# A change to a kernel

A Trainium2 kernel in raw Bass. Each change is traced through the code before it is run; then its result is given, and at the end why.

## The reference

~~~python
import numpy as np
import jax
import jax.numpy as jnp
def _softmax(x, axis=-1):
    return jax.nn.softmax(x, axis=axis)
def _gelu(x):
    return jax.nn.gelu(x, approximate=True)
def _silu(x):
    return jax.nn.silu(x)
def _sigmoid(x):
    return jax.nn.sigmoid(x)
def _layernorm(x, axis=-1, eps=1e-05):
    m = jnp.mean(x, axis=axis, keepdims=True)
    v = jnp.var(x, axis=axis, keepdims=True)
    return (x - m) / jnp.sqrt(v + eps)
def _scatter_add(tgt, idx, src, axis=0):
    return tgt.at[idx].add(src)
def _segment_sum(src, seg, n):
    return jax.ops.segment_sum(src, seg, n)
kernel_name = 'mk_cond_resid_d1_seqx_r4_7cbe75'
def setup_inputs(seed: int=0):
    np.random.seed(seed)
    _w = jnp.asarray
    def _rec_inputs():
        import jax
        import jax.numpy as jnp
        _rk = jax.random.key(seed)
        x = 7.22e-05 + 1 * jax.random.normal(jax.random.fold_in(_rk, 1), (32, 256, 256), jnp.float32)
        _lenS = 256 - jax.random.randint(jax.random.fold_in(_rk, 7), (32,), 0, max(1, 256 // 4) + 1, jnp.int32)
        _lenS2 = 256 - jax.random.randint(jax.random.fold_in(_rk, 8), (32,), 0, max(1, 256 // 4) + 1, jnp.int32)
        cond_8 = jax.random.uniform(jax.random.fold_in(_rk, 11), (32, 8), jnp.float32, 0.0, 0.999837)
        return (x, cond_8)
    x, cond_8 = _rec_inputs()
    def _L0_cond_setup():
        import jax, jax.numpy as jnp
        import numpy as np
        key = jax.random.key(seed)
        k1, k2, k3, k4, k5 = jax.random.split(key, 5)
        B, N, T, O, G = (32, 64, 256, 256, 8)
        x = jax.random.normal(k1, (B, N, T), dtype=jnp.float32)
        y = jax.random.uniform(k2, (B, G), dtype=jnp.float32)
        weight = jax.random.normal(k3, (G, O, T), dtype=jnp.float32) * (1.0 / np.sqrt(T))
        mask = jax.random.uniform(k4, (O, T), dtype=jnp.float32)
        bias = jax.random.normal(k5, (O,), dtype=jnp.float32)
        return {'x': x, 'y': y, 'weight': weight, 'mask': mask, 'bias': bias}
    _L0_cond_all = _L0_cond_setup()
    _L0_cond_in = {k: v for k, v in _L0_cond_all.items() if k in ('weight', 'mask', 'bias')}
    del _L0_cond_all
    return {'x': x, 'cond_8': cond_8, 'L0_cond_weight': _L0_cond_in['weight'], 'L0_cond_mask': _L0_cond_in['mask'], 'L0_cond_bias': _L0_cond_in['bias']}
def reference(x, cond_8, L0_cond_weight, L0_cond_mask, L0_cond_bias):
    import jax
    import jax.numpy as jnp
    def _L0_cond_ref(x, y, weight, mask, bias):
        import jax, jax.numpy as jnp
        import numpy as np
        masked_w = weight * mask[None, :, :]
        w_bot = jnp.einsum('bg,got->bot', y, masked_w)
        return jnp.einsum('bnt,bot->bno', x, w_bot) + bias
    x = x + _L0_cond_ref(x, cond_8, L0_cond_weight, L0_cond_mask, L0_cond_bias)
    return x
_drawn_inputs = setup_inputs
def setup_inputs(seed=0):
    import zlib
    import numpy as np
    out = dict(_drawn_inputs(seed))
    spreads = {}
    factors = {}
    for name, (base, spread) in spreads.items():
        noise = np.random.default_rng([zlib.crc32(name.encode()), seed]).standard_normal(out[name].shape)
        drawn = base * np.exp(spread * noise) if base else spread * noise
        out[name] = jnp.asarray(drawn.astype(out[name].dtype))
    for name, factor in factors.items():
        out[name] = (out[name] * factor).astype(out[name].dtype)
    return out
~~~

## The kernel

This version passes the check below.

~~~python
from contextlib import ExitStack
import concourse.bass as bass
from concourse import mybir
P = 128
F32 = mybir.dt.float32
F32R = mybir.dt.float32r
BF16 = mybir.dt.bfloat16
ALU = mybir.AluOpType
ACT = mybir.ActivationFunctionType
AX_X = mybir.AxisListType.X
AX_XY = mybir.AxisListType.XY
BANK = 512
TILES = 4
ROWS = P // TILES
XS = 8
OS = 4
TS = 4
WS = 4
QU = 4
WARM = 2
def conditional_residual(nc, x, cond, weight, mask, bias, out):
    B, N, T = x.shape
    G, O, _ = weight.shape
    R = P // G
    RT = R // TILES
    KC = T // P
    J = N // P
    PAIRS = B // 2
    CHUNKS = O // (R * QU)
    UNITS = CHUNKS * KC
    PAIR = 2 * J * T
    RUNS = UNITS * TILES * QU
    SPAN = O // CHUNKS
    assert O == N == T and QU * B * R == 2 * PAIR == 4 * BANK and J * O == BANK
    assert QU * T == PAIR and CHUNKS == OS == TILES == 4 and RUNS * 2 * RT == PAIR == 2 * KC * O
    assert KC == 2 and SPAN * 2 == P and QU * RT * 2 == ROWS and QU * B * RT == BANK
    x_dram = x.rearrange("(i b) (p j) t -> i p b (j t)", b=2, j=J)
    out_dram = out.rearrange("(i b) (p j) o -> i p b (j o)", b=2, j=J)
    weight_dram = weight.rearrange("g (c r q) t -> c r g (q t)", r=R, q=QU)
    mask_dram = mask.rearrange("(c r q) t -> c r (q t)", r=R, q=QU)
    with ExitStack() as ctx:
        def sb(name, shape, dt=F32):
            return ctx.enter_context(nc.sbuf_tensor(name, shape, dt))
        def psum(name, shape):
            return ctx.enter_context(nc.psum_tensor(name, shape, F32))
        def sem(name):
            return ctx.enter_context(nc.semaphore(name))
        w_raw = sb("w_raw", [P, RUNS, B, RT])
        w_hi = sb("w_hi", [P, WS, 2, KC * O], F32R)
        w_lo = sb("w_lo", [P, WS, 2, KC * O], F32R)
        weights = sb("weights", [P, CHUNKS, PAIR])
        y = sb("y", [P, B, RT])
        x_ring = sb("x_ring", [P, XS, PAIR])
        out_ring = sb("out_ring", [P, OS, PAIR])
        xt_hi = sb("xt_hi", [P, TS, KC, 2, J, P], F32R)
        xt_lo = sb("xt_lo", [P, TS, KC, 2, J, P], F32R)
        bias_rows = sb("bias_rows", [P, O])
        bias_wide = sb("bias_wide", [P, 2 * J, O])
        ident = sb("ident", [P, P])
        one_at = sb("one_at", [P, SPAN + P], BF16)
        one_of = sb("one_of", [P, QU, B, RT], BF16)
        firsts = sb("firsts", [P, ROWS])
        cond_rows = sb("cond_rows", [B, G])
        cond_wide = sb("cond_wide", [B, R, G])
        diag = sb("diag", [P, RT])
        slots = psum("slots", [P, 4, PAIR])
        def transposes(i):
            return slots[:, 2 * (i % 2) + 1, :]
        def products(i):
            return slots[:, 2 * (i % 2), :]
        yt_psum = slots[:, 3, 0:B]
        cond_loaded = sem("cond_loaded")
        bias_loaded = sem("bias_loaded")
        bias_widened = sem("bias_widened")
        ident_zeroed = sem("ident_zeroed")
        ident_ready = sem("ident_ready")
        firsts_ready = sem("firsts_ready")
        one_zeroed = sem("one_zeroed")
        one_ready = sem("one_ready")
        cond_widened = sem("cond_widened")
        yt_ready = sem("yt_ready")
        diag_ready = sem("diag_ready")
        y_ready = sem("y_ready")
        first_loaded = [sem(f"first_loaded{h}") for h in range(2)]
        chunk_loaded = [sem(f"chunk_loaded{c}") for c in range(1, CHUNKS)]
        masked_by_dve = sem("masked_by_dve")
        masked_by_pool = sem("masked_by_pool")
        unit_ready = sem("unit_ready")
        raw_by_act = sem("raw_by_act")
        raw_by_dve = sem("raw_by_dve")
        w_hi_ready = sem("w_hi_ready")
        w_lo_first = sem("w_lo_first")
        w_lo_ready = sem("w_lo_ready")
        x_loaded = [sem(f"x_loaded{s}") for s in range(XS)]
        stored = [sem(f"stored{s}") for s in range(OS)]
        transposed = sem("transposed")
        xt_hi_ready = sem("xt_hi_ready")
        xt_lo_ready = sem("xt_lo_ready")
        products_ready = sem("products_ready")
        half_ready = sem("half_ready")
        half_done = sem("half_done")
        evacuated = sem("evacuated")
        block = ctx.enter_context(nc.Block())
        HALF = PAIR // 2
        def raw_slot(u, s):
            flat = w_raw[:].rearrange("p m b r -> p (m b r)")
            return flat[:, (2 * u + s) * PAIR:(2 * u + s + 1) * PAIR]
        def parts(i):
            high, low = (w[:, i % WS].rearrange("p b (m r) -> p m b r", r=RT) for w in (w_hi, w_lo))
            return w_raw[:, :, 2 * i:2 * i + 2, :], high, low
        @block.sync
        def _(sp):
            def load_pair(i):
                sp.dma_start(x_ring[:, i % XS, :].rearrange("p (b f) -> p b f", b=2),
                             x_dram[i]).then_inc(x_loaded[i % XS], 16)
            sp.dma_start(cond_rows[:], cond).then_inc(cond_loaded, 16)
            for h in range(2):
                cols = slice(h * HALF, (h + 1) * HALF)
                sp.dma_start(weights[:, 0, cols], weight_dram[0, :, :, cols]).then_inc(first_loaded[h], 16)
            for c in range(1, CHUNKS):
                sp.dma_start(weights[:, c, :], weight_dram[c]).then_inc(chunk_loaded[c - 1], 16)
            load_pair(0)
            load_pair(1)
            sp.dma_start(bias_rows[:], bias.rearrange("(a o) -> a o", a=1).broadcast_to([P, O])).then_inc(bias_loaded, 16)
            for i in range(2, XS):
                load_pair(i)
            for i in range(XS, PAIRS):
                sp.wait_ge(transposed, i - XS + 1)
                load_pair(i)
            for s in range(OS):
                sp.wait_ge(stored[s], 16 * (PAIRS // OS + (s == OS - 1)))
        @block.gpsimd
        def _(pool):
            nc.gpsimd.memset(ident[:], 0.0).then_inc(ident_zeroed, 1)
            pool.wait_ge(ident_zeroed, 1)
            nc.gpsimd.affine_select(out=ident[:], in_=ident[:], compare_op=ALU.not_equal, fill=1.0, base=0,
                                    pattern=[[-1, P]], channel_multiplier=1).then_inc(ident_ready, 1)
            nc.gpsimd.memset(one_at[:], 0.0).then_inc(one_zeroed, 1)
            pool.wait_ge(ident_ready, 1)
            pool.wait_ge(one_zeroed, 1)
            nc.gpsimd.tensor_copy(
                one_at[:, SPAN:2 * SPAN].rearrange("p (i r q) -> p i r q", i=TILES, q=QU),
                ident[:].rearrange("p (i f) -> p i f", i=TILES)[:, :, 0:QU * RT].rearrange("p i (q r) -> p i r q", r=RT),
            ).then_inc(one_ready, 1)
            pool.wait_ge(firsts_ready, 1)
            nc.gpsimd.tensor_copy(
                one_of[:], firsts[:, 0:QU * RT].rearrange("p (q r) -> p q r", r=RT).unsqueeze(2).broadcast_to([P, QU, B, RT]),
            ).then_inc(one_ready, 1)
            pool.wait_ge(chunk_loaded[1], 32)
            nc.gpsimd.tensor_tensor(weights[:, 2, :], weights[:, 2, :], out_ring[:, 2, :],
                                    ALU.mult).then_inc(masked_by_pool, 1)
            pool.wait_ge(bias_loaded, 16)
            nc.gpsimd.tensor_copy(bias_wide[:], bias_rows[:].unsqueeze(1).broadcast_to([P, 2 * J, O])
                                  ).then_inc(bias_widened, 1)
            for i in range(1, PAIRS):
                pool.wait_ge(w_hi_ready, i + 1)
                raw, high, low = parts(i)
                nc.gpsimd.tensor_tensor(low, raw, high.bitcast(F32), ALU.subtract).then_inc(w_lo_ready, 1)
        @block.tensor
        def _(pe):
            def transpose_pair(i):
                if i < 2:
                    pe.wait_ge(raw_by_dve, UNITS - 1 + i)
                else:
                    pe.wait_ge(xt_lo_ready, i - 1)
                pe.wait_ge(x_loaded[i % XS], 16 * (i // XS + 1))
                src = x_ring[:, i % XS, :].rearrange("p (b j t) -> p b j t", b=2, j=J)
                dst = transposes(i).rearrange("p (k b j n) -> p k b j n", k=KC, b=2, j=J)
                for k in range(KC):
                    for b in range(2):
                        for j in range(J):
                            last = nc.tensor.transpose(dst[:, k, b, j, :], src[:, b, j, k * P:(k + 1) * P], ident[:])
                last.then_inc(transposed, 1)
            def weigh_unit(u):
                c, k = u // KC, u % KC
                whole = slots[:, 2 * (u % 2):2 * (u % 2) + 2, :].rearrange("p s f -> p (s f)")
                diagonal = k == c * KC // CHUNKS
                if u >= 2:
                    pe.wait_ge(raw_by_act, u - 1)
                    pe.wait_ge(raw_by_dve, u - 1)
                if k == 0:
                    if c == 0:
                        pe.wait_ge(masked_by_dve, 2)
                    elif c == 1:
                        pe.wait_ge(masked_by_dve, 3)
                    elif c == 2:
                        pe.wait_ge(masked_by_pool, 1)
                    else:
                        pe.wait_ge(masked_by_dve, 4)
                if diagonal:
                    if u == 0:
                        pe.wait_ge(one_ready, 2)
                    at = SPAN * (1 - c % 2)
                    for i in range(TILES):
                        rows = slice(i * ROWS, (i + 1) * ROWS)
                        nc.tensor.matmul(whole[:, i * BANK:(i + 1) * BANK], one_at[rows, at:at + P],
                                         one_of[rows].rearrange("p q b r -> p (q b r)"), start=True, stop=False)
                for q in range(QU):
                    for i in range(TILES):
                        rows = slice(i * ROWS, (i + 1) * ROWS)
                        at = (i * QU + q) * B * RT
                        last = nc.tensor.matmul(whole[:, at:at + B * RT],
                                                weights[rows, c, q * T + k * P:q * T + (k + 1) * P],
                                                y[rows].rearrange("p b r -> p (b r)"), start=not diagonal,
                                                stop=not diagonal or q == QU - 1)
                        if q == QU - 1 and i % 2 == 1:
                            last.then_inc(unit_ready, 1)
            def multiply_pair(i):
                pe.wait_ge(xt_lo_ready, i + 1)
                if i == 0:
                    pe.wait_ge(w_lo_first, 1)
                else:
                    pe.wait_ge(w_lo_ready, i)
                if i >= 2:
                    pe.wait_ge(evacuated, i - 1)
                for b in range(2):
                    for j in range(J):
                        dst = products(i)[:, (b * J + j) * O:(b * J + j + 1) * O]
                        for k in range(KC):
                            high, low = xt_hi[:, i % TS, k, b, j, :], xt_lo[:, i % TS, k, b, j, :]
                            wh, wl = (w[:, i % WS, b].rearrange("p (c k f) -> p k c f", k=KC, f=SPAN)[:, k]
                                      for w in (w_hi, w_lo))
                            nc.tensor.matmul(dst, high, wh, start=(k == 0), stop=False)
                            nc.tensor.matmul(dst, high, wl, start=False, stop=False)
                            last = nc.tensor.matmul(dst, low, wh, start=False, stop=(k == KC - 1))
                    if b == 0 and i == PAIRS - 1:
                        last.then_inc(half_ready, 1)
                last.then_inc(products_ready, 1)
            pe.wait_ge(ident_ready, 1)
            pe.wait_ge(cond_widened, 1)
            nc.tensor.transpose(yt_psum, cond_wide[:].rearrange("b r g -> b (r g)"),
                                ident[0:B, 0:B]).then_inc(yt_ready, 1)
            for _ in range(WARM):
                nc.tensor.matmul(slots[:, 0, 0:P], ident[:], ident[:], start=True, stop=True)
            pe.wait_ge(y_ready, 1)
            for u in range(UNITS):
                weigh_unit(u)
            transpose_pair(0)
            transpose_pair(1)
            multiply_pair(0)
            transpose_pair(2)
            transpose_pair(3)
            for i in range(1, PAIRS):
                multiply_pair(i)
                if i + 3 < PAIRS:
                    transpose_pair(i + 3)
        @block.scalar
        def _(act):
            for h in range(2):
                cols = slice(h * HALF, (h + 1) * HALF)
                act.dma_start(out_ring[:, 0, cols], mask_dram[0, :, cols].unsqueeze(1).broadcast_to([R, G, HALF])
                              ).then_inc(first_loaded[h], 16)
            for c in range(1, CHUNKS):
                act.dma_start(out_ring[:, c, :], mask_dram[c].unsqueeze(1).broadcast_to([R, G, PAIR])
                              ).then_inc(chunk_loaded[c - 1], 16)
            def high_pair(i):
                act.wait_ge(transposed, i + 1)
                if i >= TS:
                    act.wait_ge(products_ready, i - TS + 1)
                nc.scalar.copy(xt_hi[:, i % TS].rearrange("p k b j n -> p (k b j n)"),
                               transposes(i)).then_inc(xt_hi_ready, 1)
            def high_weights(i):
                if i == 0:
                    act.wait_ge(raw_by_act, UNITS)
                    act.wait_ge(raw_by_dve, UNITS)
                if i >= WS:
                    act.wait_ge(products_ready, i - WS + 1)
                raw, high, _ = parts(i)
                nc.scalar.copy(high, raw).then_inc(w_hi_ready, 1)
            def store_pair(i):
                act.wait_ge(evacuated, i + 1)
                act.dma_start(out_dram[i], out_ring[:, i % OS, :].rearrange("p (b f) -> p b f", b=2)
                              ).then_inc(stored[i % OS], 16)
            for u in range(UNITS):
                act.wait_ge(unit_ready, 2 * u + 1)
                nc.scalar.copy(raw_slot(u, 0), slots[:, 2 * (u % 2), :]).then_inc(raw_by_act, 1)
            high_pair(0)
            high_weights(0)
            high_pair(1)
            high_weights(1)
            high_weights(2)
            for i in range(PAIRS - 1):
                if i == 0:
                    high_pair(2)
                if i + 3 < PAIRS:
                    high_pair(i + 3)
                    high_weights(i + 3)
                store_pair(i)
            for b, (done, count) in enumerate(((half_done, 1), (evacuated, PAIRS))):
                act.wait_ge(done, count)
                act.dma_start(out_dram[PAIRS - 1, :, b, :], out_ring[:, OS - 1, b * J * O:(b + 1) * J * O]
                              ).then_inc(stored[OS - 1], 16)
        @block.vector
        def _(dve):
            dve.wait_ge(cond_loaded, 16)
            nc.vector.tensor_copy(cond_wide[:], cond_rows[:].unsqueeze(1).broadcast_to([B, R, G])).then_inc(cond_widened, 1)
            dve.wait_ge(ident_ready, 1)
            nc.vector.tensor_reduce(diag[:], ident[:].rearrange("p (i r g) -> p r i g", i=TILES, r=RT), axis=AX_XY,
                                    op=ALU.add).then_inc(diag_ready, 1)
            nc.vector.tensor_reduce(firsts[:], ident[:].rearrange("p (i f) -> p f i", i=TILES), axis=AX_X,
                                    op=ALU.add).then_inc(firsts_ready, 1)
            dve.wait_ge(diag_ready, 1)
            dve.wait_ge(yt_ready, 1)
            nc.vector.tensor_tensor(y[:], yt_psum.unsqueeze(2).broadcast_to([P, B, RT]),
                                    diag[:].unsqueeze(1).broadcast_to([P, B, RT]), ALU.mult).then_inc(y_ready, 1)
            for h in range(2):
                dve.wait_ge(first_loaded[h], 32)
                cols = slice(h * HALF, (h + 1) * HALF)
                nc.vector.tensor_tensor(weights[:, 0, cols], weights[:, 0, cols], out_ring[:, 0, cols],
                                        ALU.mult).then_inc(masked_by_dve, 1)
            def mask_chunk(c):
                dve.wait_ge(chunk_loaded[c - 1], 32)
                nc.vector.tensor_tensor(weights[:, c, :], weights[:, c, :], out_ring[:, c, :],
                                        ALU.mult).then_inc(masked_by_dve, 1)
            def low_pair(i):
                dve.wait_ge(xt_hi_ready, i + 1)
                high, low = (xt[:, i % TS].rearrange("p k b j n -> p (k b j n)") for xt in (xt_hi, xt_lo))
                nc.vector.tensor_tensor(low, transposes(i), high.bitcast(F32),
                                        ALU.subtract).then_inc(xt_lo_ready, 1)
            def finish(i, lo, hi, done):
                cols = slice(lo * J * O, hi * J * O)
                if i >= OS:
                    dve.wait_ge(stored[i % OS], 16 * (i // OS))
                result = out_ring[:, i % OS, cols].rearrange("p (a r q) -> p a r q", r=RT, q=QU)
                offset = bias_wide[:].rearrange("p a o -> p (a o)")[:, cols].rearrange("p (a r q) -> p a r q", r=RT, q=QU)
                nc.vector.tensor_tensor(result, products(i)[:, cols].rearrange("p (a q r) -> p a r q", r=RT, q=QU),
                                        offset, ALU.add).then_inc(done, 1)
            for u in range(UNITS):
                if u == 1:
                    mask_chunk(1)
                if u == 4:
                    mask_chunk(3)
                dve.wait_ge(unit_ready, 2 * u + 2)
                nc.vector.tensor_copy(raw_slot(u, 1), slots[:, 2 * (u % 2) + 1, :]).then_inc(raw_by_dve, 1)
            low_pair(0)
            dve.wait_ge(w_hi_ready, 1)
            raw, high, low = parts(0)
            nc.vector.tensor_tensor(low, raw, high.bitcast(F32), ALU.subtract).then_inc(w_lo_first, 1)
            low_pair(1)
            dve.wait_ge(bias_widened, 1)
            dve.wait_ge(masked_by_pool, 1)
            for i in range(PAIRS - 1):
                dve.wait_ge(products_ready, i + 1)
                finish(i, 0, 2, evacuated)
                if i == 0:
                    low_pair(2)
                if i + 3 < PAIRS:
                    low_pair(i + 3)
            dve.wait_ge(half_ready, 1)
            finish(PAIRS - 1, 0, 1, half_done)
            dve.wait_ge(products_ready, PAIRS)
            finish(PAIRS - 1, 1, 2, evacuated)
_INS = ["x", "cond_8", "L0_cond_weight", "L0_cond_mask", "L0_cond_bias"]
def kernel(**inputs):
    import numpy as np
    import concourse.bacc as bacc
    from concourse.bass_utils import run_bass_kernel_spmd
    nc = bacc.Bacc("TRN2", target_bir_lowering=False, num_devices=1)
    arrays, args = {}, []
    for name in _INS:
        a = np.ascontiguousarray(inputs[name])
        arrays[f"in_{name}"] = a
        args.append(nc.dram_tensor(f"in_{name}", a.shape, mybir.dt.from_np(a.dtype), kind="ExternalInput").ap())
    shape = inputs["x"].shape
    out = nc.dram_tensor("out", shape, F32, kind="ExternalOutput").ap()
    conditional_residual(nc, *args, out)
    result = run_bass_kernel_spmd(nc, [arrays], core_ids=[0])
    return result.results[0]["out"]
~~~

## The check

Each version is built for the chip and then run in the instruction-level simulator with its race detector on. The run must end, and the outputs must be finite and agree with the reference within bounds. A version can fail by a data race, a semaphore race, a deadlock, NaN or inf, wrong values, a read of memory that it has not written, or a refusal by the build. The simulator fills memory that was never written with NaN and refuses most reads of bytes that still belong to an earlier tile. The race detector takes semaphore waits and drains, with what follows from them, as order. Queue order serves between TensorE's matmuls and transposes, except in the row-tile case below; on another engine it does not order a compute instruction's write after an earlier compute instruction's read, whatever the distance. It also counts as data races, when nothing orders them, two engines on one PSUM bank and 32-partition quadrant, reads included; two matmuls from different row tiles of one tiling mode into one bank and quadrant; and two Pool instructions in which different Q7 cores both read or both write the same 16 partitions, the cores being counted from each operand's start partition. A wait on an engine's compute instruction covers its earlier compute instructions. Most reads of SBUF or PSUM bytes last written under another tensor's name are refused, padding included.

## Change 1, to the kernel above

~~~diff
--- before.py
+++ after.py
@@ -8,36 +8,36 @@
 ALU = mybir.AluOpType
 ACT = mybir.ActivationFunctionType
 AX_X = mybir.AxisListType.X
-AX_XY = mybir.AxisListType.XY
+B, N, T, O, G = 32, 256, 256, 256, 8
 BANK = 512
 TILES = 4
 ROWS = P // TILES
+RT = ROWS // G
+R = TILES * RT
+QU = 4
+KC = T // P
+HO = O // P
+SPAN = R * QU
+CHUNKS = O // SPAN
+UNITS = CHUNKS * KC
+PAIRS = B // 2
+PAIR = 2 * N * KC
+HALF = PAIR // 2
+RUNS = KC * CHUNKS * TILES * QU
+BY_SPREAD = 2
 XS = 8
 OS = 4
 TS = 4
 WS = 4
-QU = 4
-WARM = 2
-def conditional_residual(nc, x, cond, weight, mask, bias, out):
-    B, N, T = x.shape
-    G, O, _ = weight.shape
-    R = P // G
-    RT = R // TILES
-    KC = T // P
-    J = N // P
-    PAIRS = B // 2
-    CHUNKS = O // (R * QU)
-    UNITS = CHUNKS * KC
-    PAIR = 2 * J * T
-    RUNS = UNITS * TILES * QU
-    SPAN = O // CHUNKS
-    assert O == N == T and QU * B * R == 2 * PAIR == 4 * BANK and J * O == BANK
-    assert QU * T == PAIR and CHUNKS == OS == TILES == 4 and RUNS * 2 * RT == PAIR == 2 * KC * O
-    assert KC == 2 and SPAN * 2 == P and QU * RT * 2 == ROWS and QU * B * RT == BANK
-    x_dram = x.rearrange("(i b) (p j) t -> i p b (j t)", b=2, j=J)
-    out_dram = out.rearrange("(i b) (p j) o -> i p b (j o)", b=2, j=J)
-    weight_dram = weight.rearrange("g (c r q) t -> c r g (q t)", r=R, q=QU)
-    mask_dram = mask.rearrange("(c r q) t -> c r (q t)", r=R, q=QU)
+SLOTS = 4
+WARM = 8
+AT_SPREAD = T
+AT_Y = AT_SPREAD + BY_SPREAD * P
+AT_BIAS = AT_Y + B * RT
+FRONT = AT_BIAS + HO
+def conditional_residual(nc, x, front, weight, mask, out):
+    assert QU * T == PAIR and O == N == T and QU * B * RT == BANK and R * BY_SPREAD == ROWS
+    assert SPAN * 2 == P and QU * RT * 2 == ROWS and KC == HO == BY_SPREAD == 2 and TILES == QU
     with ExitStack() as ctx:
         def sb(name, shape, dt=F32):
             return ctx.enter_context(nc.sbuf_tensor(name, shape, dt))
@@ -49,84 +49,82 @@
         w_hi = sb("w_hi", [P, WS, 2, KC * O], F32R)
         w_lo = sb("w_lo", [P, WS, 2, KC * O], F32R)
         weights = sb("weights", [P, CHUNKS, PAIR])
-        y = sb("y", [P, B, RT])
+        first = sb("first", [P, FRONT])
         x_ring = sb("x_ring", [P, XS, PAIR])
+        x_hi = sb("x_hi", [P, TS, PAIR], F32R)
+        x_lo = sb("x_lo", [P, TS, PAIR], F32R)
         out_ring = sb("out_ring", [P, OS, PAIR])
-        xt_hi = sb("xt_hi", [P, TS, KC, 2, J, P], F32R)
-        xt_lo = sb("xt_lo", [P, TS, KC, 2, J, P], F32R)
-        bias_rows = sb("bias_rows", [P, O])
-        bias_wide = sb("bias_wide", [P, 2 * J, O])
+        zeros = sb("zeros", [P, P])
         ident = sb("ident", [P, P])
         one_at = sb("one_at", [P, SPAN + P], BF16)
         one_of = sb("one_of", [P, QU, B, RT], BF16)
         firsts = sb("firsts", [P, ROWS])
-        cond_rows = sb("cond_rows", [B, G])
-        cond_wide = sb("cond_wide", [B, R, G])
-        diag = sb("diag", [P, RT])
-        slots = psum("slots", [P, 4, PAIR])
-        def transposes(i):
-            return slots[:, 2 * (i % 2) + 1, :]
-        def products(i):
-            return slots[:, 2 * (i % 2), :]
-        yt_psum = slots[:, 3, 0:B]
-        cond_loaded = sem("cond_loaded")
-        bias_loaded = sem("bias_loaded")
-        bias_widened = sem("bias_widened")
+        slots = psum("slots", [P, SLOTS, PAIR])
+        y = first[:, AT_Y:AT_Y + B * RT]
+        def bias(h):
+            return first[:, AT_BIAS + h:AT_BIAS + h + 1]
+        front_loaded = sem("front_loaded")
+        zeroed = sem("zeroed")
         ident_zeroed = sem("ident_zeroed")
         ident_ready = sem("ident_ready")
         firsts_ready = sem("firsts_ready")
         one_zeroed = sem("one_zeroed")
         one_ready = sem("one_ready")
-        cond_widened = sem("cond_widened")
-        yt_ready = sem("yt_ready")
-        diag_ready = sem("diag_ready")
-        y_ready = sem("y_ready")
         first_loaded = [sem(f"first_loaded{h}") for h in range(2)]
         chunk_loaded = [sem(f"chunk_loaded{c}") for c in range(1, CHUNKS)]
+        mask_spread = sem("mask_spread")
         masked_by_dve = sem("masked_by_dve")
         masked_by_pool = sem("masked_by_pool")
         unit_ready = sem("unit_ready")
         raw_by_act = sem("raw_by_act")
         raw_by_dve = sem("raw_by_dve")
-        w_hi_ready = sem("w_hi_ready")
-        w_lo_first = sem("w_lo_first")
-        w_lo_ready = sem("w_lo_ready")
         x_loaded = [sem(f"x_loaded{s}") for s in range(XS)]
         stored = [sem(f"stored{s}") for s in range(OS)]
-        transposed = sem("transposed")
-        xt_hi_ready = sem("xt_hi_ready")
-        xt_lo_ready = sem("xt_lo_ready")
+        x_hi_first = sem("x_hi_first")
+        x_lo_first = sem("x_lo_first")
+        x_hi_ready = sem("x_hi_ready")
+        x_lo_ready = sem("x_lo_ready")
+        w_hi_ready = sem("w_hi_ready")
+        w_lo_ready = sem("w_lo_ready")
         products_ready = sem("products_ready")
-        half_ready = sem("half_ready")
-        half_done = sem("half_done")
-        evacuated = sem("evacuated")
+        evacuated = [sem(f"evacuated{h}") for h in range(HO)]
         block = ctx.enter_context(nc.Block())
-        HALF = PAIR // 2
         def raw_slot(u, s):
-            flat = w_raw[:].rearrange("p m b r -> p (m b r)")
-            return flat[:, (2 * u + s) * PAIR:(2 * u + s + 1) * PAIR]
-        def parts(i):
-            high, low = (w[:, i % WS].rearrange("p b (m r) -> p m b r", r=RT) for w in (w_hi, w_lo))
-            return w_raw[:, :, 2 * i:2 * i + 2, :], high, low
+            at = 2 * ((u % KC) * CHUNKS + u // KC) + s
+            return w_raw[:].rearrange("p m b r -> p (m b r)")[:, at * PAIR:(at + 1) * PAIR]
+        def raw_pair(i):
+            return w_raw[:, :, 2 * i:2 * i + 2, :]
+        def split_pair(w, i):
+            return w[:, i % WS].rearrange("p b (m r) -> p m b r", r=RT)
         @block.sync
         def _(sp):
             def load_pair(i):
-                sp.dma_start(x_ring[:, i % XS, :].rearrange("p (b f) -> p b f", b=2),
-                             x_dram[i]).then_inc(x_loaded[i % XS], 16)
-            sp.dma_start(cond_rows[:], cond).then_inc(cond_loaded, 16)
-            for h in range(2):
-                cols = slice(h * HALF, (h + 1) * HALF)
-                sp.dma_start(weights[:, 0, cols], weight_dram[0, :, :, cols]).then_inc(first_loaded[h], 16)
+                sp.dma_start(x_ring[:, i % XS, :], x[i]).then_inc(x_loaded[i % XS], 16)
+            def store_half(i, h):
+                sp.wait_ge(evacuated[h], i + 1)
+                sp.dma_start(out[i, :, h * HALF:(h + 1) * HALF], out_ring[:, i % OS, h * HALF:(h + 1) * HALF]
+                             ).then_inc(stored[i % OS], 16)
+            sp.dma_start(first[:], front).then_inc(front_loaded, 16)
             for c in range(1, CHUNKS):
-                sp.dma_start(weights[:, c, :], weight_dram[c]).then_inc(chunk_loaded[c - 1], 16)
-            load_pair(0)
-            load_pair(1)
-            sp.dma_start(bias_rows[:], bias.rearrange("(a o) -> a o", a=1).broadcast_to([P, O])).then_inc(bias_loaded, 16)
-            for i in range(2, XS):
+                sp.dma_start(weights[:, c, :], weight[c]).then_inc(chunk_loaded[c - 1], 16)
+                if c >= BY_SPREAD:
+                    sp.dma_start(out_ring[:, c, :], mask[c - BY_SPREAD]).then_inc(chunk_loaded[c - 1], 16)
+            for i in range(XS):
                 load_pair(i)
-            for i in range(XS, PAIRS):
-                sp.wait_ge(transposed, i - XS + 1)
-                load_pair(i)
+            for i in range(PAIRS - 1):
+                if i + XS < PAIRS:
+                    if i == 0:
+                        sp.wait_ge(products_ready, HO)
+                    elif i == 1:
+                        sp.wait_ge(x_lo_first, 1)
+                    else:
+                        sp.wait_ge(x_lo_ready, i - 1)
+                    load_pair(i + XS)
+                sp.wait_ge(evacuated[0], i + 1)
+                sp.wait_ge(evacuated[1], i + 1)
+                sp.dma_start(out[i], out_ring[:, i % OS, :]).then_inc(stored[i % OS], 16)
+            store_half(PAIRS - 1, 0)
+            store_half(PAIRS - 1, 1)
             for s in range(OS):
                 sp.wait_ge(stored[s], 16 * (PAIRS // OS + (s == OS - 1)))
         @block.gpsimd
@@ -139,38 +137,34 @@
             pool.wait_ge(ident_ready, 1)
             pool.wait_ge(one_zeroed, 1)
             nc.gpsimd.tensor_copy(
-                one_at[:, SPAN:2 * SPAN].rearrange("p (i r q) -> p i r q", i=TILES, q=QU),
-                ident[:].rearrange("p (i f) -> p i f", i=TILES)[:, :, 0:QU * RT].rearrange("p i (q r) -> p i r q", r=RT),
+                one_at[:, SPAN:2 * SPAN].rearrange("p (i f) -> p i f", i=TILES),
+                ident[:].rearrange("p (i f) -> p i f", i=TILES)[:, :, 0:QU * RT],
             ).then_inc(one_ready, 1)
             pool.wait_ge(firsts_ready, 1)
             nc.gpsimd.tensor_copy(
                 one_of[:], firsts[:, 0:QU * RT].rearrange("p (q r) -> p q r", r=RT).unsqueeze(2).broadcast_to([P, QU, B, RT]),
             ).then_inc(one_ready, 1)
-            pool.wait_ge(chunk_loaded[1], 32)
-            nc.gpsimd.tensor_tensor(weights[:, 2, :], weights[:, 2, :], out_ring[:, 2, :],
-                                    ALU.mult).then_inc(masked_by_pool, 1)
-            pool.wait_ge(bias_loaded, 16)
-            nc.gpsimd.tensor_copy(bias_wide[:], bias_rows[:].unsqueeze(1).broadcast_to([P, 2 * J, O])
-                                  ).then_inc(bias_widened, 1)
-            for i in range(1, PAIRS):
-                pool.wait_ge(w_hi_ready, i + 1)
-                raw, high, low = parts(i)
-                nc.gpsimd.tensor_tensor(low, raw, high.bitcast(F32), ALU.subtract).then_inc(w_lo_ready, 1)
+            for c in range(BY_SPREAD, CHUNKS):
+                pool.wait_ge(chunk_loaded[c - 1], 32)
+                nc.gpsimd.tensor_tensor(weights[:, c, :], weights[:, c, :], out_ring[:, c, :],
+                                        ALU.mult).then_inc(masked_by_pool, 1)
+            pool.wait_ge(x_loaded[1], 16)
+            nc.gpsimd.tensor_copy(x_hi[:, 1, :], x_ring[:, 1, :]).then_inc(x_hi_first, 1)
+            pool.wait_ge(x_hi_first, 1)
+            nc.gpsimd.tensor_tensor(x_lo[:, 1, :], x_ring[:, 1, :], x_hi[:, 1, :].bitcast(F32),
+                                    ALU.subtract).then_inc(x_lo_first, 1)
         @block.tensor
         def _(pe):
-            def transpose_pair(i):
-                if i < 2:
-                    pe.wait_ge(raw_by_dve, UNITS - 1 + i)
-                else:
-                    pe.wait_ge(xt_lo_ready, i - 1)
-                pe.wait_ge(x_loaded[i % XS], 16 * (i // XS + 1))
-                src = x_ring[:, i % XS, :].rearrange("p (b j t) -> p b j t", b=2, j=J)
-                dst = transposes(i).rearrange("p (k b j n) -> p k b j n", k=KC, b=2, j=J)
-                for k in range(KC):
-                    for b in range(2):
-                        for j in range(J):
-                            last = nc.tensor.transpose(dst[:, k, b, j, :], src[:, b, j, k * P:(k + 1) * P], ident[:])
-                last.then_inc(transposed, 1)
+            def spread_masks():
+                pe.wait_ge(front_loaded, 16)
+                for n in range(BY_SPREAD):
+                    for i in range(TILES):
+                        c = (i + n) % BY_SPREAD
+                        rows = slice(i * ROWS, (i + 1) * ROWS)
+                        last = nc.tensor.matmul(slots[:, 2 + c, i * T:(i + 1) * T],
+                                                first[rows, AT_SPREAD + c * P:AT_SPREAD + (c + 1) * P],
+                                                first[rows, 0:T], start=True, stop=True)
+                last.then_inc(mask_spread, 1)
             def weigh_unit(u):
                 c, k = u // KC, u % KC
                 whole = slots[:, 2 * (u % 2):2 * (u % 2) + 2, :].rearrange("p s f -> p (s f)")
@@ -178,191 +172,176 @@
                 if u >= 2:
                     pe.wait_ge(raw_by_act, u - 1)
                     pe.wait_ge(raw_by_dve, u - 1)
-                if k == 0:
-                    if c == 0:
-                        pe.wait_ge(masked_by_dve, 2)
-                    elif c == 1:
-                        pe.wait_ge(masked_by_dve, 3)
-                    elif c == 2:
-                        pe.wait_ge(masked_by_pool, 1)
-                    else:
-                        pe.wait_ge(masked_by_dve, 4)
+                if u == 1 or u == 2:
+                    pe.wait_ge(masked_by_dve, 3)
+                if c >= BY_SPREAD and k == 0:
+                    pe.wait_ge(masked_by_pool, c - BY_SPREAD + 1)
+                for q in range(QU):
+                    if u == 0 and q % 2 == 0:
+                        pe.wait_ge(masked_by_dve, q // 2 + 1)
+                    for i in range(TILES):
+                        rows = slice(i * ROWS, (i + 1) * ROWS)
+                        at = (i * QU + q) * B * RT
+                        last = nc.tensor.matmul(whole[:, at:at + B * RT],
+                                                weights[rows, c, q * T + k * P:q * T + (k + 1) * P],
+                                                y[rows], start=True, stop=not diagonal)
+                        if not diagonal and q == QU - 1 and i % 2 == 1:
+                            last.then_inc(unit_ready, 1)
                 if diagonal:
                     if u == 0:
                         pe.wait_ge(one_ready, 2)
                     at = SPAN * (1 - c % 2)
                     for i in range(TILES):
                         rows = slice(i * ROWS, (i + 1) * ROWS)
-                        nc.tensor.matmul(whole[:, i * BANK:(i + 1) * BANK], one_at[rows, at:at + P],
-                                         one_of[rows].rearrange("p q b r -> p (q b r)"), start=True, stop=False)
-                for q in range(QU):
-                    for i in range(TILES):
-                        rows = slice(i * ROWS, (i + 1) * ROWS)
-                        at = (i * QU + q) * B * RT
-                        last = nc.tensor.matmul(whole[:, at:at + B * RT],
-                                                weights[rows, c, q * T + k * P:q * T + (k + 1) * P],
-                                                y[rows].rearrange("p b r -> p (b r)"), start=not diagonal,
-                                                stop=not diagonal or q == QU - 1)
-                        if q == QU - 1 and i % 2 == 1:
+                        last = nc.tensor.matmul(whole[:, i * BANK:(i + 1) * BANK], one_at[rows, at:at + P],
+                                                one_of[rows].rearrange("p q b r -> p (q b r)"), start=False, stop=True)
+                        if i % 2 == 1:
                             last.then_inc(unit_ready, 1)
             def multiply_pair(i):
-                pe.wait_ge(xt_lo_ready, i + 1)
-                if i == 0:
-                    pe.wait_ge(w_lo_first, 1)
+                if i >= SLOTS:
+                    pe.wait_ge(evacuated[0], i - SLOTS + 1)
+                    pe.wait_ge(evacuated[1], i - SLOTS + 1)
+                if i == 1:
+                    pe.wait_ge(x_lo_first, 1)
                 else:
-                    pe.wait_ge(w_lo_ready, i)
-                if i >= 2:
-                    pe.wait_ge(evacuated, i - 1)
-                for b in range(2):
-                    for j in range(J):
-                        dst = products(i)[:, (b * J + j) * O:(b * J + j + 1) * O]
+                    pe.wait_ge(x_lo_ready, i - 1)
+                pe.wait_ge(w_lo_ready, i)
+                for h in range(HO):
+                    for b in range(2):
+                        dst = slots[:, i % SLOTS, h * HALF + b * N:h * HALF + (b + 1) * N]
                         for k in range(KC):
-                            high, low = xt_hi[:, i % TS, k, b, j, :], xt_lo[:, i % TS, k, b, j, :]
-                            wh, wl = (w[:, i % WS, b].rearrange("p (c k f) -> p k c f", k=KC, f=SPAN)[:, k]
-                                      for w in (w_hi, w_lo))
-                            nc.tensor.matmul(dst, high, wh, start=(k == 0), stop=False)
-                            nc.tensor.matmul(dst, high, wl, start=False, stop=False)
-                            last = nc.tensor.matmul(dst, low, wh, start=False, stop=(k == KC - 1))
-                    if b == 0 and i == PAIRS - 1:
-                        last.then_inc(half_ready, 1)
-                last.then_inc(products_ready, 1)
-            pe.wait_ge(ident_ready, 1)
-            pe.wait_ge(cond_widened, 1)
-            nc.tensor.transpose(yt_psum, cond_wide[:].rearrange("b r g -> b (r g)"),
-                                ident[0:B, 0:B]).then_inc(yt_ready, 1)
+                            wh, wl = (w[:, i % WS, b, k * O + h * P:k * O + (h + 1) * P] for w in (w_hi, w_lo))
+                            xh, xl = (v[:, i % TS, (k * 2 + b) * N:(k * 2 + b + 1) * N] for v in (x_hi, x_lo))
+                            nc.tensor.matmul(dst, wh, xh, start=(k == 0), stop=False)
+                            nc.tensor.matmul(dst, wh, xl, start=False, stop=False)
+                            last = nc.tensor.matmul(dst, wl, xh, start=False, stop=(k == KC - 1))
+                    last.then_inc(products_ready, 1)
+            pe.wait_ge(zeroed, 1)
             for _ in range(WARM):
-                nc.tensor.matmul(slots[:, 0, 0:P], ident[:], ident[:], start=True, stop=True)
-            pe.wait_ge(y_ready, 1)
+                nc.tensor.matmul(slots[:, 0, 0:P], zeros[:], zeros[:], start=True, stop=True)
+            spread_masks()
             for u in range(UNITS):
                 weigh_unit(u)
-            transpose_pair(0)
-            transpose_pair(1)
-            multiply_pair(0)
-            transpose_pair(2)
-            transpose_pair(3)
+            pe.wait_ge(raw_by_act, UNITS)
+            pe.wait_ge(raw_by_dve, UNITS)
+            pe.wait_ge(x_loaded[0], 16)
+            for h in range(HO):
+                for b in range(2):
+                    for k in range(KC):
+                        last = nc.tensor.matmul(slots[:, 0, h * HALF + b * N:h * HALF + (b + 1) * N],
+                                                w_raw[:, k * RUNS // 2 + h * RUNS // 4:k * RUNS // 2 + (h + 1) * RUNS // 4, b, :],
+                                                x_ring[:, 0, (k * 2 + b) * N:(k * 2 + b + 1) * N],
+                                                start=(k == 0), stop=(k == KC - 1))
+                last.then_inc(products_ready, 1)
             for i in range(1, PAIRS):
                 multiply_pair(i)
-                if i + 3 < PAIRS:
-                    transpose_pair(i + 3)
         @block.scalar
         def _(act):
             for h in range(2):
                 cols = slice(h * HALF, (h + 1) * HALF)
-                act.dma_start(out_ring[:, 0, cols], mask_dram[0, :, cols].unsqueeze(1).broadcast_to([R, G, HALF])
-                              ).then_inc(first_loaded[h], 16)
-            for c in range(1, CHUNKS):
-                act.dma_start(out_ring[:, c, :], mask_dram[c].unsqueeze(1).broadcast_to([R, G, PAIR])
-                              ).then_inc(chunk_loaded[c - 1], 16)
-            def high_pair(i):
-                act.wait_ge(transposed, i + 1)
+                act.dma_start(weights[:, 0, cols], weight[0, :, cols]).then_inc(first_loaded[h], 16)
+            def high_x(i):
+                act.wait_ge(x_loaded[i % XS], 16 * (i // XS + 1))
                 if i >= TS:
-                    act.wait_ge(products_ready, i - TS + 1)
-                nc.scalar.copy(xt_hi[:, i % TS].rearrange("p k b j n -> p (k b j n)"),
-                               transposes(i)).then_inc(xt_hi_ready, 1)
+                    act.wait_ge(products_ready, HO * (i - TS + 1))
+                nc.scalar.copy(x_hi[:, i % TS, :], x_ring[:, i % XS, :]).then_inc(x_hi_ready, 1)
             def high_weights(i):
-                if i == 0:
+                if i == 1:
                     act.wait_ge(raw_by_act, UNITS)
                     act.wait_ge(raw_by_dve, UNITS)
                 if i >= WS:
-                    act.wait_ge(products_ready, i - WS + 1)
-                raw, high, _ = parts(i)
-                nc.scalar.copy(high, raw).then_inc(w_hi_ready, 1)
-            def store_pair(i):
-                act.wait_ge(evacuated, i + 1)
-                act.dma_start(out_dram[i], out_ring[:, i % OS, :].rearrange("p (b f) -> p b f", b=2)
-                              ).then_inc(stored[i % OS], 16)
+                    act.wait_ge(products_ready, HO * (i - WS + 1))
+                nc.scalar.copy(split_pair(w_hi, i), raw_pair(i)).then_inc(w_hi_ready, 1)
+            def finish(i):
+                act.wait_ge(products_ready, HO * i + 1)
+                if i >= OS:
+                    act.wait_ge(stored[i % OS], 16 * (i // OS))
+                nc.scalar.activation(out_ring[:, i % OS, 0:HALF], slots[:, i % SLOTS, 0:HALF], ACT.Identity,
+                                     bias=bias(0)).then_inc(evacuated[0], 1)
             for u in range(UNITS):
                 act.wait_ge(unit_ready, 2 * u + 1)
                 nc.scalar.copy(raw_slot(u, 0), slots[:, 2 * (u % 2), :]).then_inc(raw_by_act, 1)
-            high_pair(0)
-            high_weights(0)
-            high_pair(1)
             high_weights(1)
+            high_x(2)
             high_weights(2)
-            for i in range(PAIRS - 1):
-                if i == 0:
-                    high_pair(2)
+            act.wait_ge(front_loaded, 16)
+            for i in range(PAIRS):
+                finish(i)
                 if i + 3 < PAIRS:
-                    high_pair(i + 3)
+                    high_x(i + 3)
                     high_weights(i + 3)
-                store_pair(i)
-            for b, (done, count) in enumerate(((half_done, 1), (evacuated, PAIRS))):
-                act.wait_ge(done, count)
-                act.dma_start(out_dram[PAIRS - 1, :, b, :], out_ring[:, OS - 1, b * J * O:(b + 1) * J * O]
-                              ).then_inc(stored[OS - 1], 16)
         @block.vector
         def _(dve):
-            dve.wait_ge(cond_loaded, 16)
-            nc.vector.tensor_copy(cond_wide[:], cond_rows[:].unsqueeze(1).broadcast_to([B, R, G])).then_inc(cond_widened, 1)
+            nc.vector.memset(zeros[:], 0.0).then_inc(zeroed, 1)
             dve.wait_ge(ident_ready, 1)
-            nc.vector.tensor_reduce(diag[:], ident[:].rearrange("p (i r g) -> p r i g", i=TILES, r=RT), axis=AX_XY,
-                                    op=ALU.add).then_inc(diag_ready, 1)
             nc.vector.tensor_reduce(firsts[:], ident[:].rearrange("p (i f) -> p f i", i=TILES), axis=AX_X,
                                     op=ALU.add).then_inc(firsts_ready, 1)
-            dve.wait_ge(diag_ready, 1)
-            dve.wait_ge(yt_ready, 1)
-            nc.vector.tensor_tensor(y[:], yt_psum.unsqueeze(2).broadcast_to([P, B, RT]),
-                                    diag[:].unsqueeze(1).broadcast_to([P, B, RT]), ALU.mult).then_inc(y_ready, 1)
+            dve.wait_ge(mask_spread, 1)
             for h in range(2):
-                dve.wait_ge(first_loaded[h], 32)
+                dve.wait_ge(first_loaded[h], 16)
                 cols = slice(h * HALF, (h + 1) * HALF)
-                nc.vector.tensor_tensor(weights[:, 0, cols], weights[:, 0, cols], out_ring[:, 0, cols],
+                nc.vector.tensor_tensor(weights[:, 0, cols], weights[:, 0, cols], slots[:, 2, cols],
                                         ALU.mult).then_inc(masked_by_dve, 1)
-            def mask_chunk(c):
-                dve.wait_ge(chunk_loaded[c - 1], 32)
-                nc.vector.tensor_tensor(weights[:, c, :], weights[:, c, :], out_ring[:, c, :],
-                                        ALU.mult).then_inc(masked_by_dve, 1)
-            def low_pair(i):
-                dve.wait_ge(xt_hi_ready, i + 1)
-                high, low = (xt[:, i % TS].rearrange("p k b j n -> p (k b j n)") for xt in (xt_hi, xt_lo))
-                nc.vector.tensor_tensor(low, transposes(i), high.bitcast(F32),
-                                        ALU.subtract).then_inc(xt_lo_ready, 1)
-            def finish(i, lo, hi, done):
-                cols = slice(lo * J * O, hi * J * O)
+            dve.wait_ge(chunk_loaded[0], 16)
+            nc.vector.tensor_tensor(weights[:, 1, :], weights[:, 1, :], slots[:, 3, :],
+                                    ALU.mult).then_inc(masked_by_dve, 1)
+            def low_x(i):
+                dve.wait_ge(x_hi_ready, i - 1)
+                nc.vector.tensor_tensor(x_lo[:, i % TS, :], x_ring[:, i % XS, :], x_hi[:, i % TS, :].bitcast(F32),
+                                        ALU.subtract).then_inc(x_lo_ready, 1)
+            def low_weights(i):
+                dve.wait_ge(w_hi_ready, i)
+                nc.vector.tensor_tensor(split_pair(w_lo, i), raw_pair(i), split_pair(w_hi, i).bitcast(F32),
+                                        ALU.subtract).then_inc(w_lo_ready, 1)
+            def finish(i):
+                dve.wait_ge(products_ready, HO * (i + 1))
                 if i >= OS:
                     dve.wait_ge(stored[i % OS], 16 * (i // OS))
-                result = out_ring[:, i % OS, cols].rearrange("p (a r q) -> p a r q", r=RT, q=QU)
-                offset = bias_wide[:].rearrange("p a o -> p (a o)")[:, cols].rearrange("p (a r q) -> p a r q", r=RT, q=QU)
-                nc.vector.tensor_tensor(result, products(i)[:, cols].rearrange("p (a q r) -> p a r q", r=RT, q=QU),
-                                        offset, ALU.add).then_inc(done, 1)
+                nc.vector.tensor_scalar(out_ring[:, i % OS, HALF:PAIR], slots[:, i % SLOTS, HALF:PAIR], bias(1), None,
+                                        ALU.add).then_inc(evacuated[1], 1)
             for u in range(UNITS):
-                if u == 1:
-                    mask_chunk(1)
-                if u == 4:
-                    mask_chunk(3)
                 dve.wait_ge(unit_ready, 2 * u + 2)
                 nc.vector.tensor_copy(raw_slot(u, 1), slots[:, 2 * (u % 2) + 1, :]).then_inc(raw_by_dve, 1)
-            low_pair(0)
-            dve.wait_ge(w_hi_ready, 1)
-            raw, high, low = parts(0)
-            nc.vector.tensor_tensor(low, raw, high.bitcast(F32), ALU.subtract).then_inc(w_lo_first, 1)
-            low_pair(1)
-            dve.wait_ge(bias_widened, 1)
-            dve.wait_ge(masked_by_pool, 1)
-            for i in range(PAIRS - 1):
-                dve.wait_ge(products_ready, i + 1)
-                finish(i, 0, 2, evacuated)
-                if i == 0:
-                    low_pair(2)
+            low_weights(1)
+            low_x(2)
+            low_weights(2)
+            dve.wait_ge(front_loaded, 16)
+            for i in range(PAIRS):
+                finish(i)
                 if i + 3 < PAIRS:
-                    low_pair(i + 3)
-            dve.wait_ge(half_ready, 1)
-            finish(PAIRS - 1, 0, 1, half_done)
-            dve.wait_ge(products_ready, PAIRS)
-            finish(PAIRS - 1, 1, 2, evacuated)
-_INS = ["x", "cond_8", "L0_cond_weight", "L0_cond_mask", "L0_cond_bias"]
+                    low_x(i + 3)
+                    low_weights(i + 3)
 def kernel(**inputs):
     import numpy as np
     import concourse.bacc as bacc
     from concourse.bass_utils import run_bass_kernel_spmd
+    x, cond, weight, mask, bias = (np.asarray(inputs[name]) for name in (
+        "x", "cond_8", "L0_cond_weight", "L0_cond_mask", "L0_cond_bias"))
+    x_in = x.reshape(PAIRS, 2, N, KC, P).transpose(0, 4, 3, 1, 2).reshape(PAIRS, P, PAIR)
+    weight_in = weight.reshape(G, CHUNKS, TILES, QU, RT, T).transpose(1, 2, 4, 0, 3, 5).reshape(CHUNKS, P, PAIR)
+    rows = mask.reshape(CHUNKS, TILES, QU, RT, T)
+    mask_in = np.broadcast_to(rows[BY_SPREAD:].transpose(0, 1, 3, 2, 4)[:, :, :, None],
+                              (CHUNKS - BY_SPREAD, TILES, RT, G, QU, T)).reshape(CHUNKS - BY_SPREAD, P, PAIR)
+    front = np.zeros((P, FRONT), np.float32)
+    front[:, 0:T] = rows[:BY_SPREAD].transpose(2, 0, 1, 3, 4).reshape(P, T)
+    spread = front[:, AT_SPREAD:AT_Y].reshape(TILES, BY_SPREAD, R, BY_SPREAD, R, G)
+    for c in range(BY_SPREAD):
+        for r in range(R):
+            spread[:, c, r, c, r, :] = 1.0
+    front[:, AT_SPREAD:AT_Y] = spread.reshape(P, BY_SPREAD * P)
+    y = np.zeros((TILES, RT, G, B, RT), np.float32)
+    for r in range(RT):
+        y[:, r, :, :, r] = cond.T
+    front[:, AT_Y:AT_BIAS] = y.reshape(P, B * RT)
+    front[:, AT_BIAS:FRONT] = bias.reshape(HO, P).T
     nc = bacc.Bacc("TRN2", target_bir_lowering=False, num_devices=1)
     arrays, args = {}, []
-    for name in _INS:
-        a = np.ascontiguousarray(inputs[name])
+    for name, a in (("x", x_in), ("front", front), ("weight", weight_in), ("mask", mask_in)):
+        a = np.ascontiguousarray(a)
         arrays[f"in_{name}"] = a
         args.append(nc.dram_tensor(f"in_{name}", a.shape, mybir.dt.from_np(a.dtype), kind="ExternalInput").ap())
-    shape = inputs["x"].shape
-    out = nc.dram_tensor("out", shape, F32, kind="ExternalOutput").ap()
+    out = nc.dram_tensor("out", (PAIRS, P, PAIR), F32, kind="ExternalOutput").ap()
     conditional_residual(nc, *args, out)
     result = run_bass_kernel_spmd(nc, [arrays], core_ids=[0])
-    return result.results[0]["out"]
+    got = np.asarray(result.results[0]["out"]).reshape(PAIRS, P, HO, 2, N)
+    return np.ascontiguousarray(got.transpose(0, 3, 4, 2, 1).reshape(B, N, O))
~~~

### Trace

1. Hunks, in the diff's order.
- Constants move to module level: RT=4, R=16, SPAN=64, UNITS=8, PAIRS=16, PAIR=1024, HALF=512, RUNS=128, WARM=8, FRONT=642.
- Buffers: `first`, `x_hi`, `x_lo` and `zeros` are added; the `xt_*`, bias, cond and diag tensors go. `slots` stays at four slots, with slot s on banks 2s and 2s+1.
- Semaphores: `front_loaded`, `zeroed`, `mask_spread`, `x_hi_first`, `x_lo_first`, `x_hi_ready`, `x_lo_ready` and two `evacuated` are added.
- `raw_slot` is now k-major.
- Sync queue: front, weights, two masks, x, and all stores.
- Pool: `one_at` order, masks of chunks 2 and 3, the split of x for pair 1.
- TensorE: `spread_masks` into slots 2 and 3; `weigh_unit` with the diagonal matmul last; pair 0 in plain fp32; pairs from 1 on with weights stationary.
- ScalarE and VectorE: x splits, and a half-slot `finish` each.
- Host: x, weight, mask, front and out are laid out by numpy.

2. Space. `w_raw` 65536, `w_hi`+`w_lo` 32768, `weights` 16384, `first` 2568, `x_ring` 32768, `x_hi`+`x_lo` 32768, `out_ring` 16384, and the small ones 2560 make 201736 bytes per partition. That is under about 208 KiB. PSUM is 16 KiB, exactly eight banks.

3. Loads. `first` is written by one DMA, and `spread_masks` has `pe.wait_ge(front_loaded, 16)`. `chunk_loaded[0]` gets 16 and VectorE waits for 16. `chunk_loaded[1]` and `[2]` get weight plus mask, and Pool waits for 32. `first_loaded[h]` gets 16 and the wait is 16. Each count needs every increment made on it up to then.

4. `spread_masks`: do different row tiles meet in a bank? The output is `slots[:, 2 + c, i * T:(i + 1) * T]` with `c = (i + n) % BY_SPREAD`, and the operands start at partition 32i with K=32.
- n=0: i=0 gives c=0, columns 0:256, bank 4. i=1 gives c=1, columns 256:512, bank 6. i=2 gives c=0, 512:768, bank 5. i=3 gives c=1, 768:1024, bank 7.
- n=1: i=0 gives bank 6, i=1 gives bank 4, i=2 gives bank 7, i=3 gives bank 5.
So bank 4 takes row tile 0 and then row tile 1, bank 6 takes 1 and then 0, bank 5 takes 2 and then 3, and bank 7 takes 3 and then 2. All outputs cover 128 partitions, hence all four quadrants. The columns are disjoint, but that does not help: the Trainium skill's PSUM page says two TensorE writes from different row tiles of one tiling mode into one bank and quadrant collide.

5. Does something order those writes? Between n=0, i=0 and n=1, i=1 lie three matmuls, no `wait_ge` and no drain. The only increment is `last.then_inc(mask_spread, 1)`, after all eight. The rotation by n spaces the writes apart, yet the check takes queue order between TensorE instructions except across row tiles. The pair stays unordered, on every schedule.

6. Does `weigh_unit` have the same collision? `at = (i * QU + q) * B * RT` is 512i+128q, so row tile i writes only bank i, or bank 4+i for odd u. The diagonal matmul writes `i * BANK`, the same bank. Row tiles stay apart there. Unit 1 returns to banks 4 to 7 after `masked_by_dve` reaches 3, which follows `mask_spread`. The WARM matmuls use all 128 rows, another tiling mode.

7. Accumulation in a diagonal unit, u=0, tile 0. The q matmuls now come first, each with `start=True, stop=not diagonal`. q=0 writes columns 0:128 and sets their bits. q=1 has start again; by the Trainium skill's PSUM page it clears the written-bits of the whole 2 KiB bank and not the data, then sets only 128:256. q=2 and q=3 repeat this. After q=3 only columns 384:512 have their bits set. Then the one-hot matmul with `start=False` over all 512 columns adds in 384:512 and overwrites 0:384. Three quarters of the weights in the diagonal units (u=0, 2, 5, 7) become a bare identity pattern. The old code issued the identity first with the only start, so every q added. Non-diagonal units read the data without needing the bits and stay right. This is a second certain fault.

8. Layout of the raw weights. `at = 2 * ((u % KC) * CHUNKS + u // KC) + s`; u=5 has k=1, c=2, giving slot 12, runs 96 to 103. Pair 0 takes `k * RUNS // 2 + h * RUNS // 4`, so k=1, h=1 starts at run 96, chunks 2 and 3. That agrees with output row 128. `firsts` sums over i with a width of 32, and `one_at` no longer swaps q and r; this fits the host's order (c, tile, q, r).

9. Split operands. For pair 1, Pool writes `x_hi[:, 1]`, waits for `x_hi_first`, then writes `x_lo`; TensorE waits for `x_lo_first`. ScalarE makes x 2 as its first `x_hi_ready`, and `low_x(2)` waits for 1. Pair 4 reuses slot 0, which pair 0 never used; pair 5 waits for `products_ready` 4, the end of pair 1. At i=15, `multiply_pair` waits for `x_lo_ready` 14 and `w_lo_ready` 15, and both totals exist.

10. PSUM sharing in the steady loop. ScalarE reads the first bank of a slot after 2i+1 while TensorE writes the second; VectorE reads the second after 2i+2. The banks differ. Pair 4 waits for both `evacuated` at 1 before reusing slot 0.

11. Ring reuse and ending. Load 8 waits for `products_ready` 2; load 9 waits for `x_lo_first`, after both Pool reads; load 10 waits for `x_lo_ready` 1. `finish(4)` waits for `stored[0]` 16. The last pair stores two halves, so `stored[3]` ends at 80, as waited. No cycle appears.

12. Forecast. Two faults stand, both independent of schedule. The row-tile meeting in banks 4 to 7 runs before unit 0 and is a reported race by the check's own terms. The race should come first.

Verdict before the run: it fails with a data race (chance of passing: 3 in 100).

### Result

The version was refused by the build.

~~~text
AssertionError: matmul: the stationary operand (lhsT) lowers to [[16384, 128], [128, 32], [1, 4]], which must be a [K, M] pattern with exactly one free dimension (got 3 dims including the partition dim); slice or rearrange lhsT so its free dims merge (the compiler back end: "RHS AP can only have one free dimension")
  line 344, in kernel: conditional_residual(nc, *args, out)
  line 156, in conditional_residual: @block.tensor
  line 231, in _: last = nc.tensor.matmul(slots[:, 0, h * HALF + b * N:h * HALF + (b + 1) * N],
~~~

## Trying a fix

The message concerns the stationary operand: partition step 16384, then 32 runs 128 apart, each of 4 elements. `w_raw` is `[P, RUNS, B, RT]`, so a run holds `B * RT` = 128 elements. Pair 0's new matmul takes `RUNS // 4` = 32 runs at one `b`: two free dimensions that cannot merge, since 4 is not 128. Change 1 set this off by making raw weights stationary; its other stationary slices are contiguous. A repair must supply 128 adjacent fp32 weights per `h`, `b`, `k`. One ScalarE copy into `w_first` does so and leaves the raw writers and splits untouched. Steps 4, 5 and 7 also found real faults that this refusal hid: the mask matmuls need a wait between rotations, and a diagonal bank needs only one start.

~~~diff
--- before.py
+++ after.py
@@ -55,4 +55,5 @@
         x_lo = sb("x_lo", [P, TS, PAIR], F32R)
         out_ring = sb("out_ring", [P, OS, PAIR])
+        w_first = sb("w_first", [P, 2, KC * O])
         zeros = sb("zeros", [P, P])
         ident = sb("ident", [P, P])
@@ -81,4 +82,5 @@
         x_loaded = [sem(f"x_loaded{s}") for s in range(XS)]
         stored = [sem(f"stored{s}") for s in range(OS)]
+        w_first_ready = sem("w_first_ready")
         x_hi_first = sem("x_hi_first")
         x_lo_first = sem("x_lo_first")
@@ -159,4 +161,6 @@
                 pe.wait_ge(front_loaded, 16)
                 for n in range(BY_SPREAD):
+                    if n > 0:
+                        pe.wait_ge(mask_spread, n)
                     for i in range(TILES):
                         c = (i + n) % BY_SPREAD
@@ -165,5 +169,5 @@
                                                 first[rows, AT_SPREAD + c * P:AT_SPREAD + (c + 1) * P],
                                                 first[rows, 0:T], start=True, stop=True)
-                last.then_inc(mask_spread, 1)
+                    last.then_inc(mask_spread, 1)
             def weigh_unit(u):
                 c, k = u // KC, u % KC
@@ -185,5 +189,5 @@
                         last = nc.tensor.matmul(whole[:, at:at + B * RT],
                                                 weights[rows, c, q * T + k * P:q * T + (k + 1) * P],
-                                                y[rows], start=True, stop=not diagonal)
+                                                y[rows], start=not diagonal or q == 0, stop=not diagonal)
                         if not diagonal and q == QU - 1 and i % 2 == 1:
                             last.then_inc(unit_ready, 1)
@@ -225,4 +229,5 @@
             pe.wait_ge(raw_by_act, UNITS)
             pe.wait_ge(raw_by_dve, UNITS)
+            pe.wait_ge(w_first_ready, 1)
             pe.wait_ge(x_loaded[0], 16)
             for h in range(HO):
@@ -230,5 +235,5 @@
                     for k in range(KC):
                         last = nc.tensor.matmul(slots[:, 0, h * HALF + b * N:h * HALF + (b + 1) * N],
-                                                w_raw[:, k * RUNS // 2 + h * RUNS // 4:k * RUNS // 2 + (h + 1) * RUNS // 4, b, :],
+                                                w_first[:, b, k * O + h * P:k * O + (h + 1) * P],
                                                 x_ring[:, 0, (k * 2 + b) * N:(k * 2 + b + 1) * N],
                                                 start=(k == 0), stop=(k == KC - 1))
@@ -262,4 +267,7 @@
                 act.wait_ge(unit_ready, 2 * u + 1)
                 nc.scalar.copy(raw_slot(u, 0), slots[:, 2 * (u % 2), :]).then_inc(raw_by_act, 1)
+            act.wait_ge(raw_by_act, UNITS)
+            act.wait_ge(raw_by_dve, UNITS)
+            nc.scalar.copy(w_first[:].rearrange("p b (m r) -> p m b r", r=RT), raw_pair(0)).then_inc(w_first_ready, 1)
             high_weights(1)
             high_x(2)
@@ -277,5 +285,5 @@
             nc.vector.tensor_reduce(firsts[:], ident[:].rearrange("p (i f) -> p f i", i=TILES), axis=AX_X,
                                     op=ALU.add).then_inc(firsts_ready, 1)
-            dve.wait_ge(mask_spread, 1)
+            dve.wait_ge(mask_spread, BY_SPREAD)
             for h in range(2):
                 dve.wait_ge(first_loaded[h], 16)
~~~

Each slice of `w_first` is 128 adjacent elements, so the operand has one free dimension. The new tensor takes 4096 bytes, 205832 in all, under about 208 KiB. ScalarE copies after both raw counts reach 8, without waiting for pair 0, so no cycle arises. `mask_spread` now ends at 2, as VectorE waits. One start per diagonal bank leaves the later columns' bits clear, and the identity then adds everywhere. A further build rule or an unseen fault remains the risk. Chance of passing: 81 in 100.

The patched version passed the check.

The pass confirms that a contiguous `w_first` satisfies the build, and that the three mends together give a clean run; it proves neither the `mask_spread` wait nor the single start alone, and nothing ran on a chip. The patch cures the fault. It gives up 4096 bytes and pair 0's direct read of `w_raw`, which now waits for a ScalarE copy. The mask matmuls do not "need a wait": giving each row tile its own banks would also serve. Nor must a repair supply 128 adjacent weights: the message asks for one free dimension and does not ask for a step of 1, and with x stationary again the raw weights would not be the stationary operand at all.

## Why change 1 failed

The rule that decides the case comes from the build's message: the stationary operand must be a [K, M] pattern with one free dimension. Two free dimensions such as these, 32 runs of 4 elements, merge only where the outer step equals the inner count times the inner step. Before the change only elementwise instructions read `w_raw`. The stationary operands for the pairs came from `xt_hi` and `xt_lo`, whose slices end in 128 adjacent elements.

On a chip. The build refuses this version, so no program exists and nothing reaches a chip.

The trace in hindsight. Step 8 visited the refused line. It quoted `k * RUNS // 2 + h * RUNS // 4` and checked that run 96 matches output row 128, but did not ask whether the slice could be stationary. No step wrote out that operand's steps and counts, although the declaration `sb("w_raw", [P, RUNS, B, RT])` and the index `b, :` give them.

Step 5 miscounts: between n=0, i=0 and n=1, i=1 lie four matmuls, not three.

Step 12 counts two faults and expects the race first; there was a third, the operand's shape, and it came first. The two faults forecast were never run unmended, because the build stopped first. The row-tile meeting of steps 4 and 5 follows from the check's text and the PSUM page; the patched version orders the two rotations by a wait on `mask_spread`. The lost sums of step 7 follow from the PSUM page's rule on start; the patched version keeps the one-hot matmul last and gives start only to q=0 in a diagonal unit.

To carry over. When a change gives a matmul a new stationary operand, or changes the layout of one, write out that slice's [step, count] list and check that its free dims merge into one, as well as checking that its indices are right.
